# A change to a kernel

A Trainium2 kernel in raw Bass. Each change is traced through the code before it is run; then its result is given, and at the end why.

## The inputs

From the reference program:

~~~python
kernel_name = 'mk_decoder_postln_d2_seqx_r8_7c4b15'
~~~

The reference program's inputs, by name, type and shape:

~~~text
x: float32 [4, 256, 128]
ctx_1024: float32 [4, 256, 128]
L0_attn_W: float32 [128, 128]
L0_attn_ln_gamma: float32 [128]
L0_attn_ln_beta: float32 [128]
L0_attn_eta: float32 []
L0_attn_lam_logit: float32 []
L0_xattn_igate_kernel: float32 [384, 4]
L0_xattn_igate_bias: float32 [4]
L0_xattn_fgate_kernel: float32 [384, 4]
L0_xattn_fgate_bias: float32 [4]
L0_xattn_outnorm_scale: float32 [128]
L0_ffn_router_w: float32 [128, 14]
L0_ffn_w1: float32 [14, 128, 256]
L0_ffn_b1: float32 [14, 256]
L0_ffn_w2: float32 [14, 256, 128]
L0_ffn_b2: float32 [14, 128]
L1_attn_Wq: float32 [128, 128]
L1_attn_Wk: float32 [128, 128]
L1_attn_Wv: float32 [128, 128]
L1_attn_Wo: float32 [128, 128]
L1_attn_norm_w: float32 [16]
L1_xattn_Wq: float32 [128, 128]
L1_xattn_bq: float32 [128]
L1_xattn_Wk: float32 [128, 128]
L1_xattn_bk: float32 [128]
L1_xattn_Wv: float32 [128, 128]
L1_xattn_bv: float32 [128]
L1_xattn_Wo: float32 [128, 128]
L1_xattn_bo: float32 [128]
L1_ffn_w1_w: float32 [512, 128]
L1_ffn_w1_s: float32 [512]
L1_ffn_w2_w: float32 [512, 128]
L1_ffn_w2_s: float32 [512]
L1_ffn_h1_w: float32 [512, 512]
L1_ffn_h1_s: float32 [512]
L1_ffn_h2_w: float32 [512, 512]
L1_ffn_h2_s: float32 [512]
L1_ffn_w3_w: float32 [128, 512]
L1_ffn_w3_s: float32 [128]
~~~

## The kernel

This version passes the check below. Parts that the changes do not touch are left out, as marked.

~~~python
from contextlib import ExitStack
import numpy as np
import concourse.bass as bass
import concourse.mybir as mybir
F32 = mybir.dt.float32
BF16 = mybir.dt.bfloat16
I32 = mybir.dt.int32
U32 = mybir.dt.uint32
ALU = mybir.AluOpType
ACT = mybir.ActivationFunctionType
AX = mybir.AxisListType
P = 128
D = 128
NB = 4
S = 256
T = NB * S
NT = T // P
HALVES = S // P
DH = 8
C = 16
NJ = S // C
XH, XD = 4, 32
E, FF = 14, 256
NSEG = (T + E * (P - 1)) // P
LH, LD = 8, 16
AH, AD = 16, 8
HID = 512
LN_EPS = 1e-5
MASKED = -float(2 ** 15)
CONST = {}
# ... lines 31 to 57 left out
NCONST = max(b for _, b in CONST.values())
def decoder(nc, x, ctx, xT_d, ctxT_d, consts, cbf, w, out, upto=99):
    es = ExitStack()
    with es:
        def sb(name, shape, dt=F32):
            return es.enter_context(nc.sbuf_tensor(name, shape, dt))
        def sem(name):
            return es.enter_context(nc.semaphore(name))
        cst = sb("cst", [P, NCONST])
        def K(name):
            a, b = CONST[name]
            return cst[:, a:b]
# ... lines 70 to 81 left out
        ps = es.enter_context(nc.psum_tensor("ps", [P, 8, 512], F32))
# ... lines 83 to 129 left out
        xs_scr = nc.dram_tensor("xs_scr", [NSEG * P, D], F32, kind="Internal").ap()
        ys_scr = nc.dram_tensor("ys_scr", [NSEG * P, D], F32, kind="Internal").ap()
        u_scr = nc.dram_tensor("u_scr", [NB, S, D], F32, kind="Internal").ap()
        k_scr = nc.dram_tensor("k_scr", [NB, 3, AD, AH * S], BF16, kind="Internal").ap()
        block = es.enter_context(nc.Block())
        NPR = NB * NJ * (C - 1)
# ... lines 136 to 139 left out
        X = work[:, 4 * T:6 * T].rearrange("p (v t) -> p v t", v=2)
# ... lines 141 to 169 left out
        J_DVE = 8
# ... lines 171 to 179 left out
        N_LAGS = C - 1
# ... lines 181 to 238 left out
        def done(ins, wait=True):
            steps["n"] += 1
            ins.then_inc(v, 1)
            if wait:
                nc.vector.wait_ge(v, steps["n"])
        def rsqrt(src, n, first=0):
            e = nc.vector
            y, h, u = (a[:, first:first + n] for a in (rs_y, rs_h, rs_t))
            done(e.tensor_scalar(u.bitcast(I32), src.bitcast(I32), 1, None, ALU.logical_shift_right))
            done(e.tensor_scalar(y.bitcast(I32), u.bitcast(I32), -1.0, 1597463007.0, ALU.mult, ALU.add))
            done(e.scalar_tensor_tensor(h, src, -0.5, y, ALU.mult, ALU.mult))
            for i in range(3):
                done(e.tensor_tensor(u, h, y, ALU.mult))
                if i < 2:
                    done(e.scalar_tensor_tensor(h, u, 1.5, h, ALU.add, ALU.mult), wait=False)
                done(e.scalar_tensor_tensor(y, u, 1.5, y, ALU.add, ALU.mult))
        def norm_stats(src, stats_taken, first, last):
            e = nc.vector
            if not stats_taken:
                for n in range(first, last):
                    done(e.bn_stats(stats[:, n, :], src[:, n, :]), wait=(n == last - 1))
            for n in range(first, last):
                done(e.bn_aggr(mv[:, n, :], stats[:, n, :]), wait=(n == last - 1))
            done(e.tensor_scalar(rs_v[:, first:last], mv[:, first:last, 1], LN_EPS, None, ALU.add))
            rsqrt(rs_v[:, first:last], last - first, first)
        def layer_norm(src, dst, last_sem=None, stats_taken=False, first=0, last=NT):
            norm_stats(src, stats_taken, first, last)
            for n in range(first, last):
                i = nc.vector.tensor_scalar(dst[:, n, :], src[:, n, :], mv[:, n, 0:1], rs_y[:, n:n + 1],
                                            ALU.subtract, ALU.mult)
                if last_sem is None:
                    done(i, wait=(n == last - 1))
                else:
                    i.then_inc(last_sem, 1)
        def add_half(h, bank, other):
            e = nc.vector
            q = slice(4 * h, 4 * h + 4)
            done(e.tensor_tensor(zN[:, q, :], ps[:, bank, :].rearrange("p (n d) -> p n d", d=D), other[:, q, :], ALU.add))
            for n in range(4 * h, 4 * h + 4):
                done(e.bn_stats(stats[:, n, :], zN[:, n, :]), wait=(n == NT - 1))
        turns = {"pe": 0, "act": 0}
        def pe_turn(src, ready, base, banks=(6, 7), halves=(0, 1)):
            if 0 in halves:
                if turns["pe"]:
                    nc.tensor.wait_ge(xt_sb, 2 * turns["pe"])
                turns["pe"] += 1
            for h in halves:
                for n in range(4 * h, 4 * h + 4):
                    nc.tensor.wait_ge(ready, base + n + 1)
                    nc.tensor.transpose(ps[:, banks[h], (n % 4) * P:(n % 4 + 1) * P], src[:, n, :],
                                        K("ident")).then_inc(xt_ps, 1)
        def act_turn(dst, banks=(6, 7), halves=(0, 1)):
            turns["act"] += 0 in halves
            k = turns["act"] - 1
            for h in halves:
                nc.scalar.wait_ge(xt_ps, NT * k + 4 * (h + 1))
                nc.scalar.copy(dst[:, h * 512:(h + 1) * 512], ps[:, banks[h], :]).then_inc(xt_sb, 1)
        X_ps = [ps[:, 2 * a:2 * a + 2, :].rearrange("p b c -> p (b c)") for a in (0, 3)]
        def chunks(a, j0, j1):
            return a.rearrange("p (b j t) -> p b j t", b=NB, t=C)[:, :, j0:j1, :]
# ... lines 299 to 383 left out
            def k3(a, b):
                return kT[:, :].rearrange("p (c t) -> p c t", t=C)[:, :, a:b]
            def products(lag):
                if lag > 2:
                    e.wait_ge(n_ps, 2 * (lag - 2))
                e.tensor_tensor(prod[:, lag % 2, 0:2 * n_of[lag - 1]].rearrange("p (c t) -> p c t", c=NB * NJ),
                                k3(lag, C), k3(0, C - lag), ALU.mult).then_inc(pr_ok, 1)
# ... lines 391 to 501 left out
        N_IN = 6
        def inner_norm(e, first, last, step):
            e.wait_ge(ld_g0, 32)
            for n in range(first, last):
                step(e.tensor_scalar(aN[:, n, :], zN[:, n, :], mv[:, n, 0:1], rs_y[:, n:n + 1], ALU.subtract, ALU.mult),
                     n == last - 1)
            q = slice(first, last)
            step(e.tensor_tensor(aN[:, q, :], aN[:, q, :], g0[:, 0:1, :].broadcast_to([P, last - first, D]), ALU.mult))
            step(e.tensor_tensor(zN[:, q, :], aN[:, q, :], bN[:, q, :], ALU.add))
        def pool_inner_norm(e):
            e.wait_ge(in_stats, 1)
            count = [0]
            def step(i, wait=True):
                count[0] += 1
                i.then_inc(in_pool, 1)
                if wait:
                    e.wait_ge(in_pool, count[0])
            inner_norm(e, N_IN, NT, step)
        phases = {"sync": [], "pool": [pool_delta, pool_inner_norm], "act": [act_delta], "dve": [dve_delta, dve_delta_out], "pe": [pe_delta]}
        LATE = {}
        def turn(n_before):
            def pe(e):
                pe_turn(xN, ln_out, NT * n_before)
            def act(e):
                act_turn(xT)
            phases["pe"].append(pe)
            phases["act"].append(act)
# ... lines 529 to 545 left out
        CT = work[:, 6 * T + 768:6 * T + 768 + 4 * 384].rearrange("p (s c) -> p s c", s=4)
# ... lines 547 to 574 left out
        NXH = NB * XH
        def pool_mlstm(e):
            e.wait_ge(fs_ok, 1)
            e.wait_ge(fs_late, 1)
            e.memset(Va[:, :, :, XD:], 1.0).then_inc(va_ok, 1)
            e.memset(m3[:, :], 0.0).then_inc(va_ok, 1)
            e.wait_ge(ld_ctx, 48)
            e.tensor_copy(Va[:, :, :, 0:XD], ctxN[:, :, :].rearrange("p n (h k) -> p n h k", k=XD)).then_inc(va_ok, 1)
        def dve_mlstm_gates(e):
            e.wait_ge(ld_w1, 80)
            e.tensor_tensor(wgc[:, :], wg[:, 1, :], wg[:, 2, :], ALU.add).then_inc(gate_w, 1)
            e.wait_ge(gate_c, 1)
            done(e.tensor_tensor(gc[:, :, :], ps[:, 5, 0:64].rearrange("p (n g) -> p n g", n=NT),
                                 wgb[:, :].unsqueeze(1).broadcast_to([P, NT, 2 * XH]), ALU.add))
        def dve_mlstm(e):
            def one_head(h):
                e.tensor_scalar(Qz[:, h, :], xT[:, :], K("hm4")[:, h:h + 1], None, ALU.mult).then_inc(qz_ok, 1)
# ... lines 592 to 625 left out
            def weigh(k):
                e.wait_ge(s_ps, k + 1)
                e.wait_ge(d_sb, k + 1)
                if k >= 4 and k % 2 == 0:
                    e.wait_ge(pv_ps, k // 2 - 1)
                e.scalar_tensor_tensor(CT[:, k % 4, :], ps[:, 2 + k % 2, 0:384], float(XD) ** -0.5, Dm[:, k % 2, :],
                                       ALU.mult, ALU.mult).then_inc(ct_sb, 1)
            def normalise(b):
                e.wait_ge(t_ps, b + 1)
                tt = ps[:, 5, :].rearrange("p (f h k) -> p f h k", f=HALVES, h=XH)
                done(e.tensor_copy(nrm_s[:, :, 0:XH], tt[:, :, :, XD]))
                done(e.scalar_tensor_tensor(nrm_a[:, :, 0:XH], nrm_s[:, :, 0:XH], -1.0, nrm_s[:, :, 0:XH], ALU.mult, ALU.max))
                done(e.tensor_tensor(nrm_a[:, :, 0:XH], nrm_a[:, :, 0:XH], enm[:, :, XH * b:XH * b + XH], ALU.max))
                done(e.tensor_scalar(nrm_a[:, :, 0:XH], nrm_a[:, :, 0:XH], 1e-6, None, ALU.add))
                done(e.reciprocal(nrm_s[:, :, 0:XH], nrm_a[:, :, 0:XH]))
                e.tensor_tensor(aN[:, 2 * b:2 * b + 2, :].rearrange("p f (h k) -> p f h k", k=XD), tt[:, :, :, 0:XD],
                                nrm_s[:, :, 0:XH].unsqueeze(3).broadcast_to([P, HALVES, XH, XD]), ALU.mult).then_inc(h_sb, 1)
            g32 = aN[:, :, :].rearrange("p n (h k) -> p (n h) k", k=XD)
            b32 = bN[:, :, :].rearrange("p n (h k) -> p (n h) k", k=XD)
            G = NT * XH
# ... lines 646 to 682 left out
            def decays(k):
                b, h = divmod(k, XH)
                e.wait_ge(e_ps, k + 1)
                if k >= 2:
                    e.wait_ge(ct_sb, k - 1)
                e.activation(Dm[:, k % 2, 0:S], ps[:, k % 2, 0:S], ACT.Exp, bias=gg[:, 0, k:k + 1])
                e.activation(Dm[:, k % 2, S:], ps[:, k % 2, S:384], ACT.Exp, bias=gg[:, 1, k:k + 1]).then_inc(d_sb, 1)
            def take_out(b):
                e.wait_ge(pv_ps, XH // 2 * (b + 1))
                if b:
                    e.wait_ge(t_ps, b)
                e.copy(Oxs[:, :], ps[:, 4, :]).then_inc(o_sb, 1)
# ... lines 695 to 699 left out
        def pe_mlstm_gates(e):
            e.wait_ge(gate_w, 1)
            e.wait_ge(ld_ctx, 48)
            for n in range(NT):
                m = e.matmul(ps[:, 5, 8 * n:8 * n + 8], ctxT[:, n * P:(n + 1) * P], wgc[:, :], start=True, stop=True)
            m.then_inc(gate_c, 1)
        LATE.update(dve_gates=dve_mlstm_gates, pe_gates=pe_mlstm_gates)
        def pe_mlstm(e):
# ... lines 708 to 724 left out
            def logits(k):
# ... lines 726 to 728 left out
                E_ = ps[:, k % 2, :]
# ... lines 730 to 739 left out
            def mix(u):
                b, g = divmod(u, XH // 2)
                if g == 0 and b:
                    e.wait_ge(o_sb, b)
                e.wait_ge(ct_sb, 2 * (u + 1))
                for i in range(2):
                    e.matmul(ps[64 * i:64 * i + 64, 4, g * S:(g + 1) * S], Va[:, 2 * b, 2 * g + i, :],
                             CT[:, (2 * u + i) % 4, 0:S], start=True, stop=True)
                for i in range(2):
                    m = e.matmul(ps[64 * i:64 * i + 64, 4, g * S + P:(g + 1) * S], Va[:, 2 * b + 1, 2 * g + i, :],
                                 CT[:, (2 * u + i) % 4, S:384], start=False, stop=True, skip_group_check=True)
                m.then_inc(pv_ps, 1)
            def to_tokens(b):
                e.wait_ge(o_sb, b + 1)
                if b:
                    e.wait_ge(h_sb, b)
                else:
                    e.wait_ge(em_in, 1)
                for f in range(HALVES):
                    for g in range(2):
                        i = 2 * f + g
                        m = e.transpose(ps[:, 5, i * P:(i + 1) * P], Oxs[:, g * S + f * P:g * S + (f + 1) * P], K("ident"))
                m.then_inc(t_ps, 1)
# ... lines 763 to 827 left out
        def pool_moe(e):
            e.wait_ge(pos_ok, 1)
            e.wait_ge(ld_moe, 16 * 6)
            for n in range(NT):
                e.indirect_dma_start(xs_scr, bass.IndirectOffsetOnAxis(ap=pos[:, n:n + 1].bitcast(U32), axis=0),
                                     xN[:, n, :], None).then_inc(sorted_out, 16)
            LATE["pool_keys"](e)
            e.wait_ge(ys_out, 48)
            for n in range(NT):
                e.indirect_dma_start(aN[:, n, :], None, ys_scr,
                                     bass.IndirectOffsetOnAxis(ap=pos[:, n:n + 1].bitcast(U32), axis=0)).then_inc(y_in[n], 16)
# ... lines 839 to 853 left out
            def turn_in(s):
                if s % G3 == 0:
                    e.wait_ge(xs_in[s // G3], 16)
                if s >= 2:
                    e.wait_ge(xt2_sb, s - 1)
                e.transpose(ps[:, s % 2, 0:P], xs[:, s, :], K("ident")).then_inc(xt2_ps, 1)
            def layer1(s):
                e.wait_ge(xt2_sb, s + 1)
                e.wait_ge(w1_ok, s + 1)
                if s >= 2:
                    e.wait_ge(hT_ok, s - 1)
                for f in range(2):
                    m = e.matmul(ps[:, 2 + s % 2, f * P:(f + 1) * P], w1c[:, s % 4, f * P:(f + 1) * P], xsT[:, s, :],
                                 start=True, stop=True)
                m.then_inc(h_ps, 1)
            def layer2(s):
                e.wait_ge(hT_ok, s + 1)
                if s >= 2:
                    e.wait_ge(ys_ok, s - 1)
                k = e.value_load(eid[0:1, s:s + 1], min_val=0, max_val=E - 1)
                for f in range(2):
                    m = e.matmul(ps[:, 6 + s % 2, 0:D], hT[:, s % 4, f * P:(f + 1) * P],
                                 w2[:, f, bass.ds(k, 1), :].rearrange("p o d -> p (o d)"), start=(f == 0), stop=(f == 1))
                m.then_inc(y_ps, 1)
# ... lines 878 to 884 left out
        def act_moe(e):
            e.wait_ge(dl_ok, 1)
            e.activation(bN[:, 0, 0:NT * E].rearrange("p (n e) -> p n e", e=E), dl[:, :, :], ACT.Exp).then_inc(ex_ok, 1)
            LATE["act_keys"](e)
            for s in range(NSEG):
                e.wait_ge(h_ps, s + 1)
                if s >= 4:
                    e.wait_ge(y_ps, s - 3)
                for f in range(2):
                    i = e.activation(hT[:, s % 4, f * P:(f + 1) * P], ps[:, 2 + s % 2, f * P:(f + 1) * P], ACT.Gelu,
                                     bias=w1c[:, s % 4, FF + f:FF + f + 1])
                i.then_inc(hT_ok, 1)
# ... lines 897 to 934 left out
            def take_weights(s):
                if s >= 4:
                    e.wait_ge(hT_ok, s - 3)
                experts[s] = e.value_load(eid[0:1, s:s + 1], min_val=0, max_val=E - 1)
                e.tensor_copy(w1c[:, s % 4, :], w1[:, bass.ds(experts[s], 1), :].rearrange("p o f -> p (o f)")).then_inc(w1_ok, 1)
# ... lines 940 to 969 left out
        CL = work[:, 3 * T:6 * T].rearrange("p (s c) -> p s c", s=8)
# ... lines 971 to 986 left out
        NLH = NB * LH
        def pool_linear(e):
            e.wait_ge(pv_ps, NXH // 2)
            e.memset(Vl[:, :, :, LD:], 1.0).then_inc(vl_one, 1)
# ... lines 991 to 993 left out
            e.wait_ge(ld_l1, 16 * 12)
            e.wait_ge(ys_ok, NSEG)
            def project(b, bank):
                for i in range(2):
                    e.matmul(ps[:, bank + i, :], l1w[:, i, :], xT[:, b * 512:(b + 1) * 512], start=True, stop=True).then_inc(lq_ps, 1)
            project(0, 0)
            for n in range(NT):
                if n == NT // 2:
                    pe_turn(xN, ln_out, NT * 2, halves=(1,))
                    e.wait_ge(xt_sb, 6)
                m = e.matmul(ps[:, 4 + n // 4, (n % 4) * P:(n % 4 + 1) * P], xT[:, n * P:(n + 1) * P], l1w[:, 2, :],
                             start=True, stop=True)
            m.then_inc(lv_ps, 1)
            def scores(k):
                b, h = divmod(k, LH)
                if k >= 4:
                    e.wait_ge(lc_sb, k - 3)
                if k % (2 * LH) == 0:
                    e.wait_ge(lk_sb, k // (2 * LH) + 1)
                e.wait_ge(lz_ok, k + 1)
                c0 = b * S
                e.matmul(ps[:, k % 4, 0:S], KTs[:, c0:c0 + P], Qz[:, h, c0:c0 + S], start=True, stop=True)
                e.matmul(ps[:, k % 4, S:384], KTs[:, c0 + P:c0 + S], Qz[:, h, c0 + P:c0 + S],
                         start=True, stop=True).then_inc(ls_ps, 1)
            def mix(u):
                b, g = divmod(u, LH // 4)
                if g == 0 and b >= 2:
                    e.wait_ge(lo_sb, b - 1)
                e.wait_ge(lc_sb, 4 * (u + 1))
                if u == 0:
                    e.wait_ge(lv_sb, 1)
                for i in range(4):
                    e.matmul(ps[32 * i:32 * i + 32, 4 + b % 2, g * S:(g + 1) * S], Vl[:, 2 * b, 4 * g + i, :],
                             CL[:, (4 * u + i) % 8, 0:S], start=True, stop=True)
                for i in range(4):
                    m = e.matmul(ps[32 * i:32 * i + 32, 4 + b % 2, g * S + P:(g + 1) * S], Vl[:, 2 * b + 1, 4 * g + i, :],
                                 CL[:, (4 * u + i) % 8, S:384], start=False, stop=True, skip_group_check=True)
                m.then_inc(lo_ps, 1)
            def to_tokens(b):
                e.wait_ge(lo_sb, b + 1)
                e.wait_ge(lk_sb, 2)
                if b >= 2:
                    e.wait_ge(lh_sb, b - 1)
                for i in range(4):
                    f, g = divmod(i, 2)
                    m = e.transpose(ps[:, 6 + b % 2, i * P:(i + 1) * P], Osb[:, (b % 2) * 512 + g * S + f * P:(b % 2) * 512 + g * S + (f + 1) * P],
                                    K("ident"))
                m.then_inc(lt_ps, 1)
            for k in range(NLH):
                scores(k)
                if k == 3:
                    project(1, 6)
                if k % 4 == 1 and k > 4:
                    mix((k - 5) // 4)
                if k % LH == 4 and k > LH:
                    to_tokens(k // LH - 1)
            mix(NLH // 4 - 1)
            to_tokens(NB - 1)
        def pe_linear_out(e):
            e.wait_ge(lw_ok, 1)
            for n in range(NT):
                if n % 4 == 0:
                    e.wait_ge(xt_sb, 7 + n // 4)
                m = e.matmul(ps[:, 4 + n // 4, (n % 4) * P:(n % 4 + 1) * P], oT[:, n * P:(n + 1) * P], l1w[:, 3, :],
                             start=True, stop=True)
                if n % 4 == 3:
                    m.then_inc(ly_ps, 1)
        def act_linear(e):
            act_turn(xT, halves=(0,))
            e.wait_ge(lq_ps, 1)
            e.copy(Qs[:, 0:512], ps[:, 0, :]).then_inc(lq_sb, 1)
            e.wait_ge(lq_ps, 2)
            e.copy(KTs[:, 0:512], ps[:, 1, :]).then_inc(lk_sb, 1)
            act_turn(xT, halves=(1,))
            e.wait_ge(lv_ps, 1)
            e.wait_ge(vl_one, 1)
            e.copy(Vl[:, :, :, 0:LD], ps[:, 4:6, :].rearrange("p b (n h k) -> p (b n) h k", h=LH, k=LD)).then_inc(lv_sb, 1)
            e.wait_ge(lq_ps, 3)
            e.copy(Qs[:, 512:], ps[:, 6, :]).then_inc(lq_sb, 1)
            e.wait_ge(lq_ps, 4)
            e.copy(KTs[:, 512:], ps[:, 7, :]).then_inc(lk_sb, 1)
            e.wait_ge(kp_out, 16 * NB)
            for b in range(NB):
                e.wait_ge(lo_ps, LH // 4 * (b + 1))
                if b >= 2:
                    e.wait_ge(lt_ps, b - 1)
                e.copy(Osb[:, (b % 2) * 512:(b % 2) * 512 + 512], ps[:, 4 + b % 2, :]).then_inc(lo_sb, 1)
        def dve_linear(e):
            e.wait_ge(ld_l1, 16 * 12)
            e.tensor_scalar(l1w[:, 3, :], l1w[:, 3, :], nrm[:, :], None, ALU.mult).then_inc(lw_ok, 1)
            def one_head(k):
                b, h = divmod(k, LH)
                if h == 0:
                    e.wait_ge(lq_sb, b // 2 + 1)
                e.tensor_scalar(Qz[:, h, b * S:(b + 1) * S], Qs[:, b * S:(b + 1) * S], K("hm8")[:, h:h + 1], None,
                                ALU.mult).then_inc(lz_ok, 1)
            for k in range(LH):
                one_head(k)
            def normalise(b):
                e.wait_ge(lt_ps, b + 1)
                tt = ps[:, 6 + b % 2, :].rearrange("p (f h k) -> p f h k", f=HALVES, h=LH)
                su, ab = nrm_s[:, :, 0:LH], nrm_a[:, :, 0:LH]
                done(e.tensor_copy(su, tt[:, :, :, LD]))
                done(e.scalar_tensor_tensor(ab, su, -1.0, su, ALU.mult, ALU.max))
                done(e.tensor_scalar(ab, ab, 1.0, None, ALU.max))
                done(e.reciprocal(su, ab))
                e.tensor_tensor(aN[:, 2 * b:2 * b + 2, :].rearrange("p f (h k) -> p f h k", k=LD), tt[:, :, :, 0:LD],
                                su.unsqueeze(3).broadcast_to([P, HALVES, LH, LD]), ALU.mult).then_inc(lh_sb, 1)
            g16 = aN[:, :, :].rearrange("p n (h k) -> p (n h) k", k=LD)
            b16 = bN[:, :, :].rearrange("p n (h k) -> p (n h) k", k=LD)
            G = NT * LH
            def head_norm(b):
                q = slice(b * G // NB, (b + 1) * G // NB)
                e.wait_ge(lh_sb, b + 1)
                done(e.tensor_tensor(b16[:, q, :], g16[:, q, :], g16[:, q, :], ALU.mult))
                done(e.tensor_reduce(hs1[:, q], b16[:, q, :], AX.X, ALU.add))
            for k in range(NLH):
                e.wait_ge(ls_ps, k + 1)
                if k >= 8 and k % 4 == 0:
                    e.wait_ge(lo_ps, k // 4 - 1)
                e.tensor_tensor(CL[:, k % 8, :], ps[:, k % 4, 0:384], K("causal"), ALU.mult).then_inc(lc_sb, 1)
                if k + LH < NLH:
                    one_head(k + LH)
                if k % LH == 6 and k > LH:
                    normalise(k // LH - 1)
                if k % LH == 0 and k >= 2 * LH:
                    head_norm(k // LH - 2)
            head_norm(NB - 2)
            normalise(NB - 1)
            head_norm(NB - 1)
            done(e.tensor_scalar(rs_v[:, 0:G], hs1[:, 0:G], 1.0 / LD, LN_EPS, ALU.mult, ALU.add))
            rsqrt(rs_v[:, 0:G], G)
            for h in range(2):
                q = slice(h * G // 2, (h + 1) * G // 2)
                e.tensor_tensor(g16[:, q, :], g16[:, q, :], rs_y[:, q].unsqueeze(2).broadcast_to([P, G // 2, LD]),
                                ALU.mult).then_inc(lm_ok, NT // 2)
            for h in range(2):
                e.wait_ge(ly_ps, h + 1)
                add_half(h, 4 + h, xN)
            layer_norm(zN, xN, ln_out, stats_taken=True)
        def turn_heads(ready):
            phases["pe"].append(lambda e: pe_turn(aN, ready, 0))
            phases["act"].append(lambda e: act_turn(oT))
        if upto >= 3:
            phases["pool"].append(pool_linear)
            phases["act"].append(act_linear)
            phases["dve"].append(dve_linear)
            phases["pe"].append(pe_linear)
            turn_heads(lm_ok)
            phases["pe"] += [pe_linear_out, lambda e: LATE["values"](e)]
            turn(3)
        NR = 96
        ONES = float(np.array(0x3F803F80, np.uint32).view(np.float32))
        qf = work[:, 0:T]
        qr = work[:, T:2 * T]
        qp_early = work[:, 2 * T:3 * T + T // 2].bitcast(BF16).rearrange("p (c t) -> p c t", c=3)
        qp_last = arena[:, 14 * T:14 * T + 3 * S // 2].bitcast(BF16).rearrange("p (c t) -> p c t", c=3)
        def qp(c, b):
            return qp_early[:, c, b * S:(b + 1) * S] if b < NSLOT else qp_last[:, c, :]
        kf = work[:, 6 * T:7 * T]
        kr = work[:, 7 * T:8 * T]
        kp = work[:, 8 * T:9 * T + T // 2].bitcast(BF16).rearrange("p (c t) -> p c t", c=3)
        Qs_raw = [arena[:, 4 * T:6 * T], arena[:, 6 * T:8 * T], work[:, 6 * T:8 * T]]
        Ks_raw = [arena[:, 8 * T:10 * T], work[:, 9 * T:11 * T], work[:, 4 * T:6 * T]]
        NSLOT = 3
        Qt, Kt = ([a.bitcast(BF16).rearrange("p (h t) -> p h t", h=AH) for a in raw] for raw in (Qs_raw, Ks_raw))
        Vx = arena[:, 0:4 * T].rearrange("p (n h k) -> p n h k", n=NT, h=AH)
        Pb = work[:, 0:4 * T].rearrange("p (s c) -> p s c", s=8)
        Ox = work[:, 8 * T:9 * T]
        mS = sb("mS", [P, 2, 32])
        mt = sb("mt", [32, 2, P])
        mb = sb("mb", [32, 2, 3, P], BF16)
        xb = sb("xb", [P, NT, D])
        bq8 = sb("bq8", [P, 1])
        aq_ps = sem("aq_ps")
        av_ps = sem("av_ps")
        bq_ok = sem("bq_ok")
        aq_sb = sem("aq_sb")
        slot_clear = sem("slot_clear")
        av_sb = sem("av_sb")
        vx_one = sem("vx_one")
        qp_ok = [sem("qp_ok_first"), sem("qp_ok_rest")]
        pq_step = sem("pool_q_step")
        kp_ok = sem("kp_ok")
        kf_ps = sem("kf_ps")
        kstep = sem("k_split_step")
        slot_ld = [sem(f"slot_ld{i}") for i in range(NSLOT)]
        as_ps = sem("as_ps")
        as_used = sem("as_used")
        am_ps = sem("am_ps")
        am_parts = sem("am_parts")
        am_row = [sem("am_row0"), sem("am_row1")]
        at_ps = sem("at_ps")
        ap_sb = sem("ap_sb")
        ao_ps = sem("ao_ps")
        ao_sb = sem("ao_sb")
        ac_ps = sem("ac_ps")
        ah_sb = sem("ah_sb")
        ay_ps = sem("ay_ps")
        NSJ = 2 * AH // 2
        AHEAD = 3 * AH // 2
        SBANK = (0, 1, 7)
        HBANK = (7, 0)
        WIDE = NB * AH - AHEAD + 4
        def lbank(t):
            return 2 + t % 2 if t < WIDE else (2, 3, 0, 1)[t % 4]
        def pe_keys(e):
            e.wait_ge(ld_l1, 16 * 12)
            for b in range(2):
                m = e.matmul(ps[:, 6 + b, :], axw[:, 1, :], ctxT[:, b * 512:(b + 1) * 512], start=True, stop=True)
            m.then_inc(kf_ps, 1)
        def act_keys(e):
            e.wait_ge(kf_ps, 1)
            e.activation(kf, ps[:, 6:8, :].rearrange("p b c -> p (b c)"), ACT.Identity, bias=abq[:, 1:2]).then_inc(kf_ok, 1)
        def pool_keys(e):
            e.wait_ge(kf_ok, 1)
            n = 0
            for i in range(3):
                j = e.tensor_copy(kp[:, i, :], kf if i == 0 else kr)
                if i == 2:
                    j.then_inc(kp_ok, 1)
                    break
                j.then_inc(kstep, 1)
                e.wait_ge(kstep, n + 1)
                e.tensor_tensor(kr, kf if i == 0 else kr, kp[:, i, :], ALU.subtract).then_inc(kstep, 1)
                e.wait_ge(kstep, n + 2)
                n += 2
            e.wait_ge(kp_out, 16 * NB)
            e.memset(Qs_raw[2], 0.0).then_inc(slot_clear, 1)
            e.memset(Ks_raw[1], ONES).then_inc(slot_clear, 1)
        def sync_keys(e):
            e.wait_ge(kp_ok, 1)
            for b in range(NB):
                e.dma_start(k_scr[b].rearrange("c d (h t) -> (d h) c t", t=S),
                            kp[:, :, b * S:(b + 1) * S]).then_inc(kp_out, 16)
        def pool_softmax(e):
            e.wait_ge(lo_ps, NLH // 4)
            e.memset(Ks_raw[0], ONES).then_inc(slot_clear, 1)
            e.memset(Qs_raw[0], 0.0).then_inc(slot_clear, 1)
            e.memset(Vx[:, :, :, AD:], 1.0).then_inc(vx_one, 1)
            e.memset(Qs_raw[1], 0.0).then_inc(slot_clear, 1)
            e.memset(Ks_raw[2], ONES).then_inc(slot_clear, 1)
        def pe_values(e):
            for n in range(NT):
                m = e.matmul(ps[:, 2 + n // 4, (n % 4) * P:(n % 4 + 1) * P], ctxT[:, n * P:(n + 1) * P], axw[:, 2, :],
                             start=True, stop=True)
            m.then_inc(av_ps, 1)
        def pe_softmax(e):
            for b in range(2):
                e.wait_ge(xt_sb, 9 + b)
                e.matmul(ps[:, b, :], axw[:, 0, :], xT[:, b * 512:(b + 1) * 512], start=True, stop=True).then_inc(aq_ps, 1)
            e.wait_ge(av_sb, 1)
            e.wait_ge(aq_sb, 2)
            def score(s):
                b, r = divmod(s, NSJ)
                f, hp = divmod(r, AH // 2)
                if s >= 3:
                    e.wait_ge(as_used, s - 2)
                for h in range(2):
                    m = e.matmul(ps[:, SBANK[s % 3], h * S:(h + 1) * S], Qt[b % NSLOT][0:NR, 2 * hp + h, f * P:(f + 1) * P],
                                 Kt[b % NSLOT][0:NR, 2 * hp + h, :], start=True, stop=True)
                m.then_inc(as_ps, 1)
            def turn_max(b):
                e.wait_ge(as_used, NSJ * (b + 1))
                if b >= 2:
                    e.wait_ge(ah_sb, 2 * (b - 2) + 1)
                e.transpose(ps[0:32, 6, 0:P], mS[:, b % 2, :], K("ident")).then_inc(am_ps, 1)
            def logits(t):
                b, h = divmod(t, AH)
                if t < WIDE + 2:
                    if t >= 2:
                        e.wait_ge(ap_sb, t - 1)
                elif t < WIDE + 4:
                    e.wait_ge(as_used, NB * NSJ)
                else:
                    e.wait_ge(ap_sb, t - 3)
                if h == 0:
                    e.wait_ge(am_row[b % 2], 48 * (b // 2 + 1))
                for f in range(HALVES):
                    m = e.matmul(ps[:, lbank(t), f * S:(f + 1) * S], Kt[b % NSLOT][:, h, f * P:(f + 1) * P], Qt[b % NSLOT][:, h, :],
                                 start=True, stop=True)
                m.then_inc(at_ps, 1)
            def mix(u, f):
                b, g = divmod(u, AH // 4)
                if f == 0:
                    e.wait_ge(ap_sb, 4 * (u + 1))
                    if g == 0 and b:
                        e.wait_ge(ao_sb, b)
                for i in range(4):
                    m = e.matmul(ps[32 * i:32 * i + 32, 4 + g // 2, (g % 2) * S:(g % 2 + 1) * S], Vx[:, 2 * b + f, 4 * g + i, :],
                                 Pb[:, (4 * u + i) % 8, f * S:(f + 1) * S], start=(f == 0), stop=(f == 1))
                if f == 1:
                    m.then_inc(ao_ps, 1)
            def to_tokens(b, f):
                e.wait_ge(ao_sb, b + 1)
                if b or f:
                    e.wait_ge(ah_sb, 2 * b + f)
                e.wait_ge(am_parts, 3 * min(b + 2 + f, NB))
                for g in range(4):
                    m = e.transpose(ps[:, 6, g * P:(g + 1) * P], Ox[:, g * S + f * P:g * S + (f + 1) * P], K("ident"))
                m.then_inc(ac_ps, 1)
            for t in range(-AHEAD, NB * AH):
                s = t + AHEAD
                if s < NB * NSJ:
                    if s % NSJ == 0:
                        b = s // NSJ
                        e.wait_ge(slot_ld[b % NSLOT], 16 * 9 * (b // NSLOT + 1))
                    score(s)
                if s % NSJ == 1 and 0 < s // NSJ <= NB:
                    turn_max(s // NSJ - 1)
                if t >= 0:
                    logits(t)
                    if t % 4 in (1, 2) and t > 4:
                        mix((t - 5) // 4, t % 4 - 1)
                    if t % AH in (6, 10) and t > AH:
                        to_tokens(t // AH - 1, (t % AH - 6) // 4)
            mix(NB * AH // 4 - 1, 0)
            mix(NB * AH // 4 - 1, 1)
            pe_turn(aN, ah_sb, 0, HBANK, (0,))
            to_tokens(NB - 1, 0)
            to_tokens(NB - 1, 1)
            project_out(e, 0)
            pe_turn(aN, ah_sb, 0, HBANK, (1,))
            project_out(e, 1)
        def project_out(e, h):
            e.wait_ge(xt_sb, 11 + h)
            for n in range(4 * h, 4 * h + 4):
                m = e.matmul(ps[:, 2 + n // 4, (n % 4) * P:(n % 4 + 1) * P], oT[:, n * P:(n + 1) * P], axw[:, 3, :],
                             start=True, stop=True)
            m.then_inc(ay_ps, 1)
        def act_softmax(e):
            e.wait_ge(bq_ok, 1)
            for i in range(2):
                e.wait_ge(aq_ps, i + 1)
                e.activation(qf[:, i * 512:(i + 1) * 512], ps[:, i, :], ACT.Identity, bias=bq8[:, :],
                             scale=float(AD) ** -0.5).then_inc(aq_sb, 1)
            for t in range(NB * AH):
                e.wait_ge(at_ps, t + 1)
                if t >= 8 and t % 4 == 0:
                    e.wait_ge(ao_ps, t // 4 - 1)
                if t == 0:
                    e.wait_ge(pq_step, 2 * (NB - 2) + 1)
                if t == 2:
                    e.wait_ge(qp_ok[1], 3 * (NB - 1))
                e.activation(Pb[:, t % 8, :], ps[:, lbank(t), :], ACT.Exp).then_inc(ap_sb, 1)
                if t % AH == 2 and t > AH:
                    take(e, t // AH - 1)
            take(e, NB - 1)
        def take(e, b):
            e.wait_ge(ao_ps, AH // 4 * (b + 1))
            if b:
                e.wait_ge(ac_ps, 2 * b)
            e.copy(Ox[:, :], ps[:, 4:6, :].rearrange("p b c -> p (b c)")).then_inc(ao_sb, 1)
        def split_queries(e, b, parts, wait_rest):
            t = slice(b * S, (b + 1) * S)
            e.wait_ge(aq_sb, b // 2 + 1)
            for c in range(3):
                src = (qf if c == 0 else qr)[:, t]
                e.tensor_copy(qp(c, b), src).then_inc(parts, 1)
                if c < 2:
                    e.wait_ge(parts, parts_so_far(b) + c + 1)
                    wait_rest(e.tensor_tensor(qr[:, t], src, qp(c, b), ALU.subtract), c)
        def parts_so_far(b):
            return 3 * max(b - 1, 0)
        def pool_queries(e):
            e.wait_ge(ld_l1, 16 * 12)
            for b in range(1, NB):
                def wait_rest(i, c):
                    i.then_inc(pq_step, 1)
                    e.wait_ge(pq_step, 2 * (b - 1) + c + 1)
                split_queries(e, b, qp_ok[1], wait_rest)
            e.tensor_tensor(xb[:, :, :], xN[:, :, :], abr[:, 1:2, :].broadcast_to([P, NT, D]), ALU.add).then_inc(pq_step, 1)
        def dve_softmax(e):
            e.wait_ge(ld_l1, 16 * 12)
            e.tensor_scalar(bq8[:, :], abq[:, 0:1], float(AD) ** -0.5, None, ALU.mult).then_inc(bq_ok, 1)
            split_queries(e, 0, qp_ok[0], lambda i, c: done(i))
            e.wait_ge(vx_one, 1)
            e.wait_ge(av_ps, 1)
            for f in range(2):
                i = e.tensor_tensor(Vx[:, 4 * f:4 * f + 4, :, 0:AD],
                                    ps[:, 2 + f, :].rearrange("p (n h k) -> p n h k", h=AH, k=AD),
                                    abr[:, 0, :].rearrange("p (h k) -> p h k", k=AD).unsqueeze(1).broadcast_to([P, 4, AH, AD]),
                                    ALU.add)
            i.then_inc(av_sb, 1)
            def maxima(s):
                b, r = divmod(s, NSJ)
                f, hp = divmod(r, AH // 2)
                e.wait_ge(as_ps, s + 1)
                if r == 0 and b >= 2:
                    e.wait_ge(am_ps, b - 1)
                e.tensor_reduce(mS[:, b % 2, 4 * hp + f:4 * hp + f + 3:2], ps[:, SBANK[s % 3], :].rearrange("p (h k) -> p h k", h=2),
                                AX.X, ALU.max, negate=True).then_inc(as_used, 1)
            def parts_of_max(b):
                e.wait_ge(am_ps, b + 1)
                if b >= 2:
                    e.wait_ge(am_row[b % 2], 48 * (b // 2))
                o = mb[:, b % 2]
                done(e.tensor_copy(mt[:, 0, :], ps[0:32, 6, 0:P]))
                for i in range(3):
                    e.tensor_copy(o[:, i, :], mt[:, min(i, 1), :]).then_inc(am_parts, 1)
                    if i < 2:
                        e.wait_ge(am_parts, 3 * b + i + 1)
                        done(e.tensor_tensor(mt[:, 1, :], mt[:, i, :], o[:, i, :], ALU.subtract))
            def normalise(b, f):
                e.wait_ge(ac_ps, 2 * b + f + 1)
                tt = ps[:, 6, :].rearrange("p (h k) -> p h k", h=AH)
                done(e.reciprocal(nrm_s[:, f, :], tt[:, :, AD]))
                e.tensor_tensor(aN[:, 2 * b + f, :].rearrange("p (h k) -> p h k", k=AD), tt[:, :, 0:AD],
                                nrm_s[:, f, :].unsqueeze(2).broadcast_to([P, AH, AD]), ALU.mult).then_inc(ah_sb, 1)
            for b in range(NB):
                for r in range(NSJ):
# ... lines 1405 to 1417 left out
        PAIRS_Q = ((0, 3), (1, 2), (2, 1))
        PAIRS_K = ((0, 3), (0, 2), (0, 1))
        def sync_softmax(e):
            def load_keys(b):
                row = 0
                for c, n in PAIRS_K:
                    e.dma_start(Kt[b % NSLOT][row:row + n * AD, :, :].rearrange("p h t -> p (h t)"),
                                k_scr[b, c:c + n].rearrange("c d n -> (c d) n")).then_inc(slot_ld[b % NSLOT], 16)
                    row += n * AD
            def load_queries(b):
                row = 0
                for c, n in PAIRS_Q:
                    e.wait_ge(qp_ok[min(b, 1)], parts_so_far(b) + c + 1)
                    for _ in range(n):
                        e.dma_start(Qt[b % NSLOT][row:row + AD, :, :], qp(c, b)).then_inc(slot_ld[b % NSLOT], 16)
                        row += AD
# ... lines 1434 to 1440 left out
            def load_max(b):
                for i in range(3):
                    e.wait_ge(am_parts, 3 * b + i + 1)
                    e.dma_start(Qt[b % NSLOT][NR + i:NR + i + 1, :, :].rearrange("o h (f t) -> o (h f) t", f=2),
                                mb[:, b % 2, i, :]).then_inc(am_row[b % 2], 16)
            load_max(0)
            load_max(1)
            for b in range(NSLOT, NB):
                e.wait_ge(at_ps, AH * (b - NSLOT + 1))
                load_keys(b)
                load_queries(b)
# ... lines 1452 to 1520 left out
        def dve_ffn(e):
            e.wait_ge(ld_ffn, 16 * 7)
            e.tensor_tensor(fw3[:, :, :], fw3[:, :, :], fs3[:, :].unsqueeze(1).broadcast_to([P, 4, D]), ALU.mult).then_inc(fw3_ok, 1)
            for j in range(8):
                e.wait_ge(u_ps, j + 1)
                e.wait_ge(sg_ok, j + 1)
                e.scalar_tensor_tensor(fa[:, j // 4, j % 4, :], ps[:, 2 * (j % 4) + 1, :], fsc[:, 1, j % 4:j % 4 + 1],
                                       sg[:, j % 4, :], ALU.mult, ALU.mult).then_inc(h1_ok, 1)
            for h in range(2):
                e.wait_ge(fy_ps, h + 1)
                add_half(h, h, xN)
            layer_norm(zN, xN, ln_out, stats_taken=True)
# ... lines 1533 to 1536 left out
        def sync_tail(e):
            for h in range(2):
                e.wait_ge(ln_out, NT * (N_NORMS - 1) + 4 * (h + 1))
                e.dma_start(out.rearrange("(n p) d -> p n d", p=P)[:, 4 * h:4 * h + 4, :], xN[:, 4 * h:4 * h + 4, :]).then_inc(fin, 16)
            e.wait_ge(fin, 32)
            for q, n in final_loads:
                e.wait_ge(q, n)
        final_loads = [(ld_ctx, 48), (ld_w1, 80), (ld_moe, 16 * 6), (ld_l1, 16 * 12), (ld_ffn, 16 * 7)]
        N_NORMS = min(upto, 5) + 1
        @block.sync
        def _(e):
            sync_program(e)
        @block.gpsimd
        def _(e):
            for f in phases["pool"]:
                f(e)
        @block.scalar
        def _(e):
            for f in phases["act"]:
                f(e)
        @block.vector
        def _(e):
            for f in phases["dve"]:
                f(e)
        @block.tensor
        def _(e):
            for f in phases["pe"]:
                f(e)
LAST = 99
def _arrays(inputs):
    def by_width(a):
        return np.swapaxes(a.reshape(a.shape[:-1] + (AH, AD)), -1, -2).reshape(a.shape)
    g = {k: np.asarray(a) for k, a in inputs.items()}
    p = np.arange(P)
# ... lines 1571 to 1578 left out
    return {
# ... lines 1580 to 1590 left out
        "loT": c(g["L1_attn_Wo"].T), "norm_w": c(np.tile(g["L1_attn_norm_w"], LH)[:, None]),
# ... lines 1592 to 1598 left out
def _program(nc, arrays, mybir_, upto=99):
    a = {n: nc.dram_tensor("in_" + n, v.shape, mybir_.dt.from_np(v.dtype), kind="ExternalInput").ap()
         for n, v in arrays.items()}
    out = nc.dram_tensor("out_y", (T, D), F32, kind="ExternalOutput").ap()
    fixed = ("x", "ctx", "xT", "ctxT", "consts", "cbf")
    decoder(nc, a["x"], a["ctx"], a["xT"], a["ctxT"], a["consts"], a["cbf"],
            {n: v for n, v in a.items() if n not in fixed}, out, upto)
def kernel(**inputs):
    import concourse.bacc as _bacc
    from concourse import mybir as _mybir
    from concourse.bass_utils import run_bass_kernel_spmd as _run
    arrays = _arrays(inputs)
    nc = _bacc.Bacc("TRN2", target_bir_lowering=False, num_devices=1)
    _program(nc, arrays, _mybir)
    r = _run(nc, [{"in_" + n: v for n, v in arrays.items()}], core_ids=[0])
    return np.asarray(r.results[0]["out_y"]).reshape(NB, S, D)
~~~

## The check

Each version is built for the chip and then run in the instruction-level simulator with its race detector on. The run must end, and the outputs must be finite and agree with the reference within bounds. A version can fail by a data race, a semaphore race, a deadlock, NaN or inf, wrong values, a read of memory that it has not written, or a refusal by the build. The simulator fills memory that was never written with NaN and refuses most reads of bytes that still belong to an earlier tile. The race detector takes semaphore waits and drains, with what follows from them, as order. Queue order serves between TensorE's matmuls and transposes, except in the row-tile case below; on another engine it does not order a compute instruction's write after an earlier compute instruction's read, whatever the distance. It also counts as data races, when nothing orders them, two engines on one PSUM bank and 32-partition quadrant, reads included; two matmuls from different row tiles of one tiling mode into one bank and quadrant; and two Pool instructions in which different Q7 cores both read or both write the same 16 partitions, the cores being counted from each operand's start partition. A wait on an engine's compute instruction covers its earlier compute instructions. Most reads of SBUF or PSUM bytes last written under another tensor's name are refused, padding included.

## Change 1, to the kernel above

~~~diff
--- before.py
+++ after.py
@@ -1191,7 +1191,7 @@
         ah_sb = sem("ah_sb")
         ay_ps = sem("ay_ps")
         NSJ = 2 * AH // 2
-        AHEAD = 3 * AH // 2
+        AHEAD = 23
         SBANK = (0, 1, 7)
         HBANK = (7, 0)
         WIDE = NB * AH - AHEAD + 4
~~~

### Trace

1. The only hunk sets `AHEAD` from `3 * AH // 2` = 24 to 23. It feeds `WIDE = NB * AH - AHEAD + 4` (44 becomes 45), therefore `lbank` and the waits of `logits`, and the loop `for t in range(-AHEAD, NB * AH)` with `s = t + AHEAD`. Places touched: score banks 0, 1, 7; logits banks 2, 3, 0, 1; bank 6; semaphores `as_used`, `ap_sb`, `am_parts`, `ah_sb`, `slot_ld`.

2. Loop counts. AH = 16, NSJ = 16, NB = 4, so there are 64 scores and 64 logits. `t` runs from -23 to 63 and `s` from 0 to 86. All 64 scores are issued, the last at t = 40. `turn_max` fires at s = 17, 33, 49, 65, which is t = -6, 10, 26, 42. None is lost.

3. Does a logits bank change? Before, t = 44 took `(2,3,0,1)[0]` = 2; now 44 < 45 gives 2 + 0 = 2. t = 45 takes 3, t = 46 takes 0 and t = 47 takes 1 in both. The bank sequence is identical.

4. The waits do move. t = 46 now satisfies `t < WIDE + 2` = 47, so it waits for `ap_sb` 45 and not for `as_used` 64. It writes bank 0, and score(63) also used bank 0 because 63 % 3 = 0. Can the write overtake DVE's read in `maxima(63)`? TensorE has already passed `e.wait_ge(as_used, NSJ * (b + 1))` = 64 in `turn_max(3)` at t = 42. That wait orders the read before t = 46.

5. t = 47 waits for `as_used` 64 before bank 1, whose last score was 61. t = 48 is now below `WIDE + 4` = 49, so it waits for `as_used` and not for `ap_sb`, yet writes bank 2, last read by the Exp of t = 44. That read needs `ap_sb` 45, and the queue waited for exactly 45 at t = 46. t = 49 waits for 46 (bank 3, t = 45); t = 50 waits for 47 (bank 0, t = 46); t = 63 waits for 60 (bank 1, t = 59). Each wait matches the bank's last reader.

6. Bank 6 is shared by `turn_max` and `to_tokens`. The order is to_tokens(0,0) at t = 22, turn_max(2) at t = 26, to_tokens(0,1) at t = 26 later in the same trip, to_tokens(1,0) at 38, turn_max(3) at 42, to_tokens(1,1) at 42. This is the old order. turn_max(2) waits for `ah_sb` 1 and turn_max(3) for 3, both produced from earlier transposes.

7. Slots. score(48) waits for `slot_ld[0]` at 288 at t = 25; sync needs `at_ps` 16, already reached by t = 15. logits(0) now follows score(23) and needs `am_row[0]` 48, which comes from turn_max(0) after score(17). logits(16) follows score(39), after turn_max(1) at s = 33. Room remains.

8. Can the shift by one deadlock TensorE against DVE? to_tokens(0,1) at t = 26 waits for `am_parts` 9, the output of `parts_of_max(2)`. Only scores through 49 are now issued by then, formerly through 50. If DVE placed parts_of_max(2) after maxima(50), it would wait for score(50), queued behind to_tokens(0,1): a cycle. If it comes after maxima(48) or maxima(49), turn_max(2) feeds it and nothing blocks. The DVE loop body after `for r in range(NSJ):` is left out, so the printed lines do not decide this.

9. The other DVE crossings: to_tokens(0,0) now follows score(45), not 46, so `normalise(0, 0)` gets its input earlier. to_tokens(1,0) now follows score(61) and needs `ah_sb` 2, with twelve maxima since to_tokens(0,1). to_tokens(1,1) needs `am_parts` 12, and all scores are out by then. The only narrow place is step 8.

10. The tail: `pe_turn` on banks 7 and 0 and `project_out` on banks 2 and 3 depend on `ah_sb` and `xt_sb`, and lie after the loop in an unchanged order. No operand shape changes, and no space is added.

11. Weighing: banks stay the same, and the two thinned waits are covered by turn_max(3) and by logits(46). The riskiest access is logits(48) on bank 2, closed by `e.wait_ge(ap_sb, t - 1)` at t = 46. The remaining risk is a hang at to_tokens(0,1) that rests on an unseen DVE position. The forecast is a pass, with deadlock as the alternative.

Verdict before the run: it passes the check (chance of passing: 64 in 100).

### Result

The version passed the check.

## Why change 1 passed

A near version deadlocked:

~~~text
DeadlockException: Deadlock detected!
simulate(): machine quiescent with 18 timeline(s) still parked — deadlock:
  Core 0: DVE waits for PE, PE waits for DVE.
  Core 0: DVE is stuck at I-2742 (EventSemaphore, just before kernel.py:1391): am_ps (Sem236) is 2 and must be >= 3. PE I-5404 (Matmult, kernel.py:1260) would add 1, but comes 7 instructions after I-5395, where PE is stuck; 1 more instruction would add to it.
  Core 0: PE is stuck at I-5395 (Matmult, kernel.py:1293): am_parts (Sem237) is 6 and must be >= 9. DVE I-2745 (TensorCopy, kernel.py:1393) would add 1, but comes 2 instructions after I-2742, where DVE is stuck; 5 more instructions would add to it.
[cut]
~~~

From that version to this one:

~~~diff
--- before.py
+++ after.py
@@ -1192,5 +1192,5 @@
         ay_ps = sem("ay_ps")
         NSJ = 2 * AH // 2
-        AHEAD = 22
+        AHEAD = 23
         SBANK = (0, 1, 7)
         HBANK = (7, 0)
~~~

The rule comes from the code: TensorE runs its queue in order, so `turn_max(2)` must be issued before any `to_tokens` that waits for what it feeds.

In `to_tokens(0, 1)`, issued at t = 26, `e.wait_ge(am_parts, 3 * min(b + 2 + f, NB))` asks for 9. Counts 7 to 9 come from `parts_of_max(2)`, which waits for `am_ps` 3, the increment of `turn_max(2)`. That call fires at s = 49, so at t = 49 - AHEAD.

With 24 it falls at t = 25, one trip early. With 23 it falls at t = 26, where `if s % NSJ == 1` stands above `if t % AH in (6, 10)` in the loop body, so it still comes first. With 22 it falls at t = 27, one trip too late. The near version's message shows this pair: PE at `am_parts` 6 of 9, DVE at `am_ps` 2 of 3, and the PE transpose that would raise `am_ps` queued behind the stuck one.

The same edge recurs at t = 42 for `turn_max(3)` and `to_tokens(1, 1)`. Logits banks and their thinned waits also hold: logits(46) waits for `ap_sb` 45 before logits(48) reuses bank 2.

On a chip. No chip run of this version is shown, and a pass in the simulator leaves that open.

The trace in hindsight. Step 6 decided it: it set `turn_max(2)` and `to_tokens(0, 1)` both at t = 26, the former first, but did not remark that no trip was left.

Step 9 is false in "The only narrow place is step 8". The narrow places are the same-trip orders at t = 26 and t = 42, printed in the PE loop. Step 11 put the remaining hang in the right place, `to_tokens(0, 1)`, but tied it to the unseen DVE position alone.

Step 8's doubt rested on left-out DVE lines. The pass rules out a place after `maxima(50)`. The near run rules it out too: DVE had reached `parts_of_max(2)` with scores issued only through 48.

To carry over. When a lookahead count in a software-pipelined loop changes, recompute the trip of each producer and of the consumer waiting for its result on the same in-order queue, and note the margin, including their order within one trip.
